# A change to a kernel

A Trainium2 kernel in raw Bass. Each change is traced through the code before it is run; then its result is given, and at the end why.

## The kernel

This version passes the check below. Parts that the changes do not touch are left out, as marked.

~~~python
import itertools
from contextlib import ExitStack
import numpy as np
import concourse.bass as bass
from concourse import mybir
LAYERS = 4
CH = 16
BLK = 128
PAIR = 2 * CH
SUB = 4
RANGE = 64
WROWS = 2
WIDE = PAIR * WROWS
COLS = BLK // WIDE
CHUNKS = RANGE // WROWS
REGIONS = CHUNKS // COLS
BANK_REGIONS = 4
MARKS = 2
DATA = PAIR * SUB
EIGHT = 2 * DATA + MARKS * COLS
VW = RANGE // SUB // 2 * EIGHT
QUAD = 4
V_SLOTS = 2 * QUAD
ROWS = 6 * CH
FEATS = 5 * CH
EPS = 1e-5
U_, V_, E_, B_, P_, Q_ = (slice(CH * k, CH * k + CH) for k in range(6))
(D_DIA, D_GAM, D_TRACE, D_RHO, D_TOTAL, R_DIA, SWAP, R_GAM, SAME, S_DIA, S_GAM, ALL_TRACE, R_RHO, S_RHO,
 ALL_TOTAL) = range(15)
def quads(n):
# ... lines 31 to 42 left out
        def left(xyz):
            x, y, z = xyz
            return (count[0] - x - y, count[1] - 3 + x, count[2] - z, count[3] - 6 + z + y)
# ... lines 46 to 50 left out
        for special, (r, use), (s, other) in ((tri[0], (2 * J, x), (2 * J + 1, 3 - x)),
                                              (rect, (2 * J, y), (2 * K + 1, 3 - y)),
                                              (tri[1], (2 * K, z), (2 * K + 1, 3 - z))):
# ... lines 54 to 63 left out
def pair_tiles(n):
    return [tile for group in quads(n)[0] for tile in group]
def quad_ranges(n):
    return [list(dict.fromkeys(piece[2] for tile in group for piece in tile)) for group in quads(n)[0]]
def strips(n):
    groups = n // SUB
    out = [[(0, 0, 0, n)]]
    for q in range(1, groups // 2):
        out.append([(0, q, SUB * q, n - SUB * q), (n - SUB * q, groups - q, n - SUB * q, SUB * q)])
    return out + [[(0, groups // 2, n // 2, n // 2)]]
def lay_out(x):
# ... lines 75 to 77 left out
    tiles = pair_tiles(n)
# ... lines 79 to 82 left out
    for t, tile in enumerate(tiles):
        for lo, hi, r, J, half in tile:
# ... lines 85 to 87 left out
            for h, a in enumerate((x, xt)):
# ... lines 89 to 92 left out
                for e in range(2):
                    at = first_of[e] + h * CH * SUB
                    v[t, lo:hi, :, at:at + CH * SUB] = blk[:, :, e].reshape(hi - lo, RANGE // SUB // 2, CH * SUB)
    z = np.zeros((len(strips(n)), SUB, 2, CH, n), np.float32)
    for q, strip in enumerate(strips(n)):
        for at, g, j, width in strip:
            for h, a in enumerate((x, xt)):
                z[q, :, h, :, at:at + width] = a[:, SUB * g:SUB * g + SUB, j:j + width].transpose(1, 0, 2)
    v = v.reshape(len(tiles) // 2, 2, BLK, VW).transpose(0, 2, 1, 3)
    return np.ascontiguousarray(v).reshape(len(tiles) // 2, BLK, 2 * VW), *as_units(z.reshape(len(strips(n)), BLK, n))
def as_units(z):
    count, _, n = z.shape
    twos = z[:count - 1].reshape(count // 2, 2, BLK, n).transpose(0, 2, 1, 3)
    return np.ascontiguousarray(twos).reshape(count // 2, BLK, 2 * n), np.ascontiguousarray(z[count - 1, :, 0:n // 2])
def put_back(twos_out, half_out, diag_out, n):
    count = len(strips(n))
    o = np.zeros((count, BLK, n), np.float32)
# ... lines 110 to 127 left out
    v_sub = part % WROWS * COLS + part // WIDE
# ... lines 129 to 137 left out
    def gram_place(first, weight):
        m = np.zeros((BLK, FEATS))
        m[:, first:first + CH] = (v_chan[:, None] == np.arange(CH)) * -weight[:, None] / n
        return m
    def channel_spread(first, weight):
        m = np.zeros((FEATS, BLK))
        m[first:first + CH] = own_chan.T * weight / 2
        return m
# ... lines 146 to 177 left out
def build(nc, n, v, twos, half, dia, dia_pair, weights, biases, const_f32, twos_out, half_out, out_dia, where):
    F32 = mybir.dt.float32
    ALU, ACT, AX = mybir.AluOpType, mybir.ActivationFunctionType, mybir.AxisListType
# ... lines 181 to 183 left out
    per_block = BLK // SUB
    tiles = pair_tiles(n)
    spans = quad_ranges(n)
    _, late_block, late_quads = quads(n)
    todo = strips(n)
    half_strip = len(todo) - 1
    units = [(2 * d, 2 * d + 1) for d in range(half_strip // 2)]
    units.insert(4, (half_strip,))
    units.insert(13, units.pop(10))
    order = [(u, k, q) for u, unit in enumerate(units) for k, q in enumerate(unit)]
    BANK = min(512, n)
    banks = n // BANK
    quarter = n // 4
    ctx = ExitStack()
    with ctx:
        def sb(name, shape, dt=F32):
            return ctx.enter_context(nc.sbuf_tensor(name, shape, dt))
        def sem(name):
            return ctx.enter_context(nc.semaphore(name))
        Z_OWN = 13
        early = sb("early", [BLK, V_SLOTS * VW])
        ring_own = sb("ring_own", [BLK, Z_OWN, n])
        vbuf = early[:, :].rearrange("p (s w) -> p s w", s=V_SLOTS)
        f2 = early[0:FEATS, 0:n]
        own_twos = (Z_OWN - 1) // 2
        spread = ring_own[:, 2 * own_twos - 1, :].rearrange("p (g a) -> p g a", a=SUB)
        after = min(V_SLOTS * VW // n, 8) // 2
        reuse = after - 1
        TWOS = own_twos + after
# ... lines 213 to 215 left out
        def home(u):
            if units[u] == (half_strip,):
                return half_buf, TWOS, 0
            d = units[u][0] // 2
            return two_buf[d % TWOS], d % TWOS, d // TWOS
        def strip_buf(u, k):
            return home(u)[0] if units[u] == (half_strip,) else home(u)[0][:, k * n:(k + 1) * n]
        const = sb("const", [BLK, const_f32.shape[1]])
        col_sum = sb("col_sum", [BLK, nb, PAIR])
        row_sum = sb("row_sum", [BLK, groups])
# ... lines 226 to 232 left out
        f1 = sb("f1", [BLK, nb, FEATS])
        gram_own = sb("gram_own", [BLK, PAIR])
        dia_in = sb("dia_in", [BLK, nb, CH])
        dia_cov = sb("dia_cov", [FEATS, FEATS])
# ... lines 237 to 240 left out
        state = sb("state", [ROWS, FEATS + 1])
        state_t = sb("state_t", [FEATS, ROWS])
        mean_row = sb("mean_row", [1, ROWS])
        m80 = sb("m80", [1, 2, FEATS])
        m_col = sb("m_col", [FEATS, 1])
        normed = sb("normed", [97, FEATS + 1])
        feat_sum = sb("feat_sum", [BLK, 3 * CH])
        rs = sb("rs", [BLK, 2, FEATS])
        phi = sb("phi", [FEATS, FEATS])
        prod = sb("prod", [ROWS, FEATS])
        col = sb("col", [ROWS, 8])
# ... lines 252 to 273 left out
        ps = ctx.enter_context(nc.psum_tensor("ps", [BLK, 8, 512], F32))
        def regions(q):
            half = ps[:, q % 2 * 4:q % 2 * 4 + 4, 0:BANK_REGIONS * (WIDE + MARKS)]
            return half.rearrange("p b (m w) -> p b m w", m=BANK_REGIONS)
        late = slice(late_block * per_block, (late_block + 1) * per_block)
        dia_acc = ps[0:FEATS, 0, 512 - FEATS:512]
        def c(name):
            rows, at, width = where[name]
            return const[0:rows, at:at + width]
        ident, sub = c("ident"), c("sub")
        def chunk(s, k, marked):
            eight, odd = divmod(k // COLS, 2)
            at = DATA if odd and marked else DATA + MARKS * COLS if odd else 0
            wide = WIDE + MARKS if marked else WIDE
            first = s * VW + eight * EIGHT + at
            return early[:, first:first + wide * COLS].rearrange("p (e b) -> p e b", b=COLS)[:, :, k % COLS]
        def pairs_of(s):
            got = vbuf[:, s]
            return bass.AP(got.tensor, got.offset, [list(got.ap[0]), [SUB, PAIR], [EIGHT, RANGE // SUB // 2],
                                                    [DATA + MARKS * COLS, 2], [1, SUB]])
        v_in = [sem(f"v_in{s}") for s in range(V_SLOTS // 2)]
        z_in = [sem(f"z_in{s}") for s in range(TWOS + 1)]
        z_out = [sem(f"z_out{s}") for s in range(TWOS + 1)]
        const_in, dia_loaded, weights_in = sem("const_in"), sem("dia_loaded"), sem("weights_in")
        dia_scaled, dia_multiplied, dia_cov_done = sem("dia_scaled"), sem("dia_multiplied"), sem("dia_cov_done")
        gram_done, summed, sum_added = sem("gram_done"), sem("summed"), sem("sum_added")
        gram_staged, gram_added, rows_added = sem("gram_staged"), sem("gram_added"), sem("rows_added")
        spread_early, spread_late = sem("spread_early"), sem("spread_late")
        rs_done, ones_done = sem("rs_done"), sem("ones_done")
        place_done, matrices_in, beta_done = sem("place_done"), sem("matrices_in"), sem("beta_done")
        pool_own, dve_own = sem("pool_own"), sem("dve_own")
        to_pe, from_pe = sem("to_pe"), sem("from_pe")
        f2_ready, f2_done, root_in, root_out = sem("f2_ready"), sem("f2_done"), sem("root_in"), sem("root_out")
        terms_ready, col_term_done, row_term_done = sem("terms_ready"), sem("col_term_done"), sem("row_term_done")
        mixed, finished = sem("mixed"), sem("finished")
        dia_ready, dia_taken, dia_out = sem("dia_ready"), sem("dia_taken"), sem("dia_out")
        block = ctx.enter_context(nc.Block())
        @block.sync
        def _(sp):
            def load(u):
                buf, s, _ = home(u)
                sp.dma_start(buf, half if s == TWOS else twos[units[u][0] // 2]).then_inc(z_in[s], 16)
            for layer in range(LAYERS):
                sp.dma_start(wt[:, layer], weights[layer].rearrange("k c o -> c k o")).then_inc(weights_in, 16)
                sp.dma_start(bias_sb[:, layer], biases[layer].rearrange("(z k) -> z k", z=1)).then_inc(weights_in, 16)
            for t in range(0, len(tiles), 2):
                s = t % V_SLOTS
                if t >= V_SLOTS:
                    sp.wait_ge(gram_done, t - V_SLOTS + 2)
                    sp.wait_ge(summed, t - V_SLOTS + 2)
                sp.dma_start(early[:, s * VW:(s + 2) * VW], v[t // 2]).then_inc(v_in[s // 2], 16)
                if t == V_SLOTS - 2:
                    sp.dma_start(const[:, :], const_f32).then_inc(const_in, 16)
                    sp.dma_start(dia2[:, :, :], dia_pair).then_inc(dia_loaded, 16)
                    sp.dma_start(dia_in[:, :, :], dia).then_inc(dia_loaded, 16)
            sp.wait_ge(matrices_in, 16 * 13)
            sp.wait_ge(dia_cov_done, 1)
            for u in range(own_twos):
                load(u)
            sp.wait_ge(gram_done, len(tiles))
            sp.wait_ge(summed, len(tiles))
            for u in range(own_twos + 1, own_twos + 1 + reuse):
                load(u)
            sp.wait_ge(from_pe, 1)
            load(own_twos)
            for u in range(own_twos + 1 + reuse, len(units)):
                _, s, turn = home(u)
                if turn == 0 and s >= own_twos + reuse:
                    sp.wait_ge(col_term_done, banks)
                    sp.wait_ge(row_term_done, 1)
                    sp.wait_ge(dia_ready, 1)
                if turn:
                    sp.wait_ge(z_out[s], 16 * turn)
                load(u)
            for s in range(TWOS):
                sp.wait_ge(z_out[s], 16 * len(range(s, half_strip // 2, TWOS)))
            sp.wait_ge(z_out[TWOS], 16)
            sp.wait_ge(dia_out, 16 * 4)
        @block.gpsimd
        def _(pool):
            own = [0]
            def link(ins):
                own[0] += 1
                ins.then_inc(pool_own, 1)
                pool.wait_ge(pool_own, own[0])
            def add_quad(q):
                got = stage[:, q % 2].rearrange("p (m e) w -> p m e w", e=2)
                total = gram_all[:, :, 0:WIDE].rearrange("p (m e) w -> p m e w", e=2)
                pool.wait_ge(gram_staged, q + 1)
                if q:
                    pool.wait_ge(rows_added, q)
                for k, r in enumerate(spans[q]):
                    rows = row_sum[:, r * REGIONS:(r + 1) * REGIONS].rearrange("p (m e) -> p m e", e=2)
                    for e in range(2):
                        last = nc.gpsimd.tensor_tensor(rows[:, :, e], rows[:, :, e],
                                                       got[:, :, e, k if e else WIDE + k], ALU.add)
                last.then_inc(rows_added, 1)
                if q == len(spans) - 1:
                    pool.wait_ge(rows_added, len(spans))
                    pool.wait_ge(matrices_in, 16 * 13)
                    nc.gpsimd.tensor_tensor(spread[:, late], row_sum[:, late].unsqueeze(2).to_broadcast([BLK, per_block, SUB]),
                                            c("v_sub").unsqueeze(1).to_broadcast([BLK, per_block, SUB]),
                                            ALU.mult).then_inc(spread_late, 1)
                if q:
                    pool.wait_ge(gram_added, q)
                for e in range(2):
                    at = MARKS if e else 0
                    last = nc.gpsimd.tensor_tensor(total[:, :, e], total[:, :, e], got[:, :, e, at:at + WIDE], ALU.add)
                last.then_inc(gram_added, 1)
            link(nc.gpsimd.memset(gram_all[:, :, :], 0.0))
            link(nc.gpsimd.memset(col_sum[:, :, :], 0.0))
            link(nc.gpsimd.memset(row_sum[:, :], 0.0))
            pool.wait_ge(weights_in, 16 * 2 * LAYERS)
            coefs, mean_coefs = place
            def w(k):
                return wt[:, :, k, :]
            def put(dst, a, b, op=ALU.add):
                link(nc.gpsimd.tensor_tensor(dst, a, b, op))
            def neg(dst, a):
                link(nc.gpsimd.tensor_scalar(dst, a, -1.0, None, ALU.mult))
            link(nc.gpsimd.memset(coefs, 0.0))
            link(nc.gpsimd.memset(mean_coefs, 0.0))
            UR, VR, ER, BR, PR, QR = range(6)
# ... lines 397 to 424 left out
            mb = mean_coefs
            def more(rb, cols, a, op=ALU.add):
                put(mb[:, :, rb, cols], mb[:, :, rb, cols], a, op)
            for rb, r, s_ in ((UR, R_RHO, S_RHO), (VR, R_GAM, S_GAM), (ER, R_DIA, S_DIA)):
# ... lines 429 to 443 left out
            own[0] += 1
            nc.gpsimd.tensor_tensor(mb[:, :, BR, E_], mb[:, :, BR, E_], td, ALU.subtract).then_inc(pool_own, 1)
            pool.wait_ge(pool_own, own[0])
            nc.gpsimd.memset(col[:, 7:8], 0.0).then_inc(place_done, 1)
            for t, tile in enumerate(tiles):
                pool.wait_ge(summed, t + 1)
                if t:
                    pool.wait_ge(sum_added, t)
                blocks = list(dict.fromkeys(piece[3] for piece in tile))
                for J in blocks:
# ... lines 454 to 459 left out
            add_quad(len(spans) - 1)
            pool.wait_ge(gram_added, len(spans))
            left = REGIONS // 2
            while left:
# ... lines 464 to 469 left out
            nc.gpsimd.tensor_tensor(rs[:, 0, 3 * CH:4 * CH], gram_own[:, 0:CH], gram_own[:, CH:], ALU.add)
            nc.gpsimd.tensor_tensor(rs[:, 1, 4 * CH:], gram_own[:, 0:CH], gram_own[:, CH:], ALU.subtract).then_inc(rs_done, 1)
            nc.gpsimd.memset(ones, 1.0).then_inc(ones_done, 1)
        @block.scalar
        def _(act):
            for q in range(len(spans)):
                act.wait_ge(gram_done, QUAD * (q + 1))
                if q >= 2:
                    act.wait_ge(gram_added, q - 1)
                nc.scalar.activation(stage[:, q % 2].rearrange("p (b m) w -> p b m w", m=BANK_REGIONS),
                                     regions(q), ACT.Copy).then_inc(gram_staged, 1)
                if q == 1:
                    act.wait_ge(dia_multiplied, 1)
                    nc.scalar.activation(dia_cov[:, :], dia_acc, ACT.Copy).then_inc(dia_cov_done, 1)
                if q == 5:
                    act.wait_ge(place_done, 1)
                if 5 <= q < 17:
                    m, rb = divmod(q - 5, 6)
                    dst = (step_m, step_mean)[m]
                    act.dma_start(dst[rb * CH:(rb + 1) * CH], place[m][:, :, rb, :]).then_inc(matrices_in, 16)
                if q == 17:
                    act.wait_ge(beta_done, 1)
                    act.dma_start(step_mean[96:97], brow[:, :, :]).then_inc(matrices_in, 16)
                if q == max(len(spans) - 2, 17):
                    act.wait_ge(matrices_in, 16 * 13)
                    act.wait_ge(rows_added, len(spans) - late_quads)
                    for a in range(SUB):
                        for first, end in [p for p in ((0, late.start), (late.stop, groups)) if p[0] < p[1]]:
                            last = nc.scalar.activation(spread[:, first:end, a], row_sum[:, first:end], ACT.Copy,
                                                        scale=c("v_sub")[:, a:a + 1])
                    last.then_inc(spread_early, 1)
            def root(layer):
                act.wait_ge(root_in, layer + 1)
                nc.scalar.activation(col[:, 4:5], col[:, 3:4], ACT.Sqrt).then_inc(root_out, 1)
            root(0)
            act.wait_ge(f2_ready, 1)
            for b in range(banks):
                last = nc.scalar.activation(f2[:, b * BANK:(b + 1) * BANK], ps[0:FEATS, 4 + b, 0:BANK], ACT.Copy,
                                            scale=c("feat_scale"))
            last.then_inc(f2_done, 1)
            for layer in range(1, LAYERS):
                root(layer)
            for b in range(banks):
                act.wait_ge(terms_ready, 2 + b)
                nc.scalar.activation(col_term[:, b * BANK:(b + 1) * BANK], ps[:, 4 + b, 0:BANK],
                                     ACT.Copy).then_inc(col_term_done, 1)
            for p, (u, k, q) in enumerate(order):
                buf, s, _ = home(u)
                if k == len(units[u]) - 1:
                    act.wait_ge(finished, p + 1)
                    act.dma_start(half_out if s == TWOS else twos_out[units[u][0] // 2], buf).then_inc(z_out[s], 16)
                if q == half_strip:
                    act.wait_ge(dia_taken, 1)
                    for m in range(4):
                        act.dma_start(out_dia[m], dia_sb[32 * m:32 * m + CH, :]).then_inc(dia_out, 16)
        @block.vector
        def _(dve):
            own = [0]
            def link(ins):
                own[0] += 1
                ins.then_inc(dve_own, 1)
                dve.wait_ge(dve_own, own[0])
            tt = nc.vector.tensor_tensor
            for t in range(len(tiles)):
                s = t % V_SLOTS
                dve.wait_ge(v_in[s // 2], 16 * (t // V_SLOTS + 1))
                if t >= sums:
                    dve.wait_ge(sum_added, t - sums + 1)
                nc.vector.tensor_reduce(
                    part_sum[:, t % sums],
                    pairs_of(s), AX.XYZ, ALU.add).then_inc(summed, 1)
                if t == 4:
                    dve.wait_ge(const_in, 16)
                    dve.wait_ge(dia_loaded, 32)
                    tt(dia2s[:, :, :], dia2[:, :, :], c("dia_scale").unsqueeze(1).to_broadcast([BLK, nb, FEATS]),
                       ALU.mult).then_inc(dia_scaled, 1)
                    nc.vector.tensor_copy(f1[:, :, 2 * CH:3 * CH], dia_in[:, :, :])
                    nc.vector.tensor_reduce(feat_sum[:, 2 * CH:], dia_in[:, :, :].rearrange("p b c -> p c b"), AX.X, ALU.add)
                    nc.vector.tensor_copy(state[:, 0:FEATS], c("state"))
                    link(nc.vector.tensor_copy(state_t[:, :], c("state_t")))
                if t == 8:
                    dve.wait_ge(weights_in, 16 * 2 * LAYERS)
                    link(nc.vector.tensor_reduce(beta[:, :], bias_sb[:, :, :], AX.X, ALU.add))
                    link(nc.vector.memset(brow[:, :, :], 0.0))
                    nc.vector.tensor_copy(brow[:, :, 0:4 * CH],
                                          beta[:, :].unsqueeze(2).to_broadcast([1, LAYERS, 4 * CH])).then_inc(beta_done, 1)
                    link(nc.vector.memset(rs[:, :, :], 0.0))
                    link(nc.vector.memset(normed[:, :], 0.0))
                    nc.vector.memset(normed[96:97, FEATS:FEATS + 1], 1.0)
                    nc.vector.memset(m80[:, :, :], 0.0)
                    link(nc.vector.memset(mean_row[:, :], 0.0))
                if t == 12:
                    dve.wait_ge(dia_cov_done, 1)
                    link(tt(dia_cov[:, :], dia_cov[:, :], c("blocks"), ALU.mult))
            dve.wait_ge(matrices_in, 16 * 13)
            dve.wait_ge(sum_added, len(tiles))
            dve.wait_ge(from_pe, 1)
            by_row = ps[:, 0, 0:nb * PAIR].rearrange("p (b c) -> p b c", c=PAIR)
            nc.vector.scalar_tensor_tensor(f1[:, :, 0:CH], col_sum[:, :, CH:], 1.0 / n, by_row[:, :, 0:CH],
                                           ALU.mult, ALU.add)
            link(nc.vector.scalar_tensor_tensor(f1[:, :, CH:2 * CH], col_sum[:, :, 0:CH], 1.0 / n, by_row[:, :, CH:],
                                                ALU.mult, ALU.add))
            nc.vector.tensor_reduce(feat_sum[:, 0:2 * CH], f1[:, :, 0:2 * CH].rearrange("p b c -> p c b"), AX.X,
                                    ALU.add).then_inc(to_pe, 1)
            dve.wait_ge(to_pe, 1)
            dve.wait_ge(from_pe, 2)
            mean = ps[:, 2, 0:3 * CH]
            link(tt(f1[:, :, 0:3 * CH], f1[:, :, 0:3 * CH], mean.unsqueeze(1).to_broadcast([BLK, nb, 3 * CH]),
                    ALU.subtract))
            tt(f1[:, :, 3 * CH:4 * CH], f1[:, :, 0:CH], f1[:, :, CH:2 * CH], ALU.add)
            tt(f1[:, :, 4 * CH:], f1[:, :, 0:CH], f1[:, :, CH:2 * CH], ALU.subtract).then_inc(to_pe, 1)
            for k in range(2):
                nc.vector.tensor_copy(mean_row[:, 2 * k * CH:2 * (k + 1) * CH].rearrange("p (r c) -> p r c", r=2),
                                      mean[0:1, 2 * k * CH:(2 * k + 1) * CH].unsqueeze(1).to_broadcast([1, 2, CH]))
            nc.vector.tensor_copy(m80[:, 0, 3 * CH:4 * CH], mean[0:1, 0:CH])
            nc.vector.tensor_scalar(m80[:, 1, 3 * CH:4 * CH], mean[0:1, 0:CH], 2.0 * n, None,
                                    ALU.mult).then_inc(to_pe, 1)
            dve.wait_ge(from_pe, 3)
            nc.vector.tensor_copy(state[:, FEATS:], ps[0:ROWS, 0, 0:1])
            nc.vector.tensor_copy(m_col[:, :], ps[0:FEATS, 0, 1:2])
            link(tt(phi[:, :], ps[0:FEATS, 3, 0:FEATS], c("block_scale"), ALU.mult))
            tt(phi[:, :], phi[:, :], dia_cov[:, :], ALU.add).then_inc(to_pe, 1)
            pe_in, pe_out = 4, 3
            for layer in range(LAYERS):
                dve.wait_ge(from_pe, pe_out + 1)
                link(tt(col[:, 0:1], state[:, FEATS:], ps[0:ROWS, 0, 0:1], ALU.subtract))
                link(tt(col[:, 1:2], col[:, 0:1], col[:, 0:1], ALU.mult))
                link(tt(prod[:, :], state[:, 0:FEATS], ps[0:ROWS, 1, 0:FEATS], ALU.mult))
                nc.vector.tensor_reduce(col[:, 2:3], prod[:, :], AX.X, ALU.add).then_inc(to_pe, 1)
                dve.wait_ge(from_pe, pe_out + 2)
                nc.vector.tensor_scalar(col[:, 3:4], ps[0:ROWS, 2, 0:1], EPS, None, ALU.add).then_inc(root_in, 1)
                dve.wait_ge(root_out, layer + 1)
                link(nc.vector.reciprocal(col[:, 5:6], col[:, 4:5]))
                link(tt(col[:, 2:3], col[:, 5:6], col[:, 5:6], ALU.mult))
                link(tt(col[:, 2:3], col[:, 2:3], col[:, 3:4], ALU.mult))
                link(nc.vector.tensor_scalar(col[:, 2:3], col[:, 2:3], -0.5, 1.5, ALU.mult, ALU.add))
                link(tt(col[:, 5:6], col[:, 5:6], col[:, 2:3], ALU.mult))
                nc.vector.tensor_scalar(normed[0:ROWS, 0:FEATS], state[:, 0:FEATS], col[:, 5:6], None, ALU.mult)
                tt(normed[0:ROWS, FEATS:], col[:, 0:1], col[:, 5:6], ALU.mult).then_inc(to_pe, 1)
                dve.wait_ge(from_pe, pe_out + 3)
                tt(state[:, :], state[:, :], ps[0:ROWS, 3, 0:FEATS + 1], ALU.add)
                tt(mean_row[:, :], mean_row[:, :], ps[0:1, 2, 256:256 + ROWS], ALU.add)
                tt(state_t[:, :], state_t[:, :], ps[0:FEATS, 0, 256:256 + ROWS], ALU.add).then_inc(to_pe, 1)
                pe_in, pe_out = pe_in + 3, pe_out + 3
            dve.wait_ge(to_pe, pe_in)
            tt(coef[:, 3], state_t[:, V_], state_t[:, P_], ALU.subtract)
            link(tt(coef[:, 4], state_t[:, U_], state_t[:, P_], ALU.subtract))
# ... lines 617 to 619 left out
            nc.vector.tensor_copy(coef_t[:, :, :], coef[:, 0:2].rearrange("f h c -> f (h c)").unsqueeze(1).to_broadcast(
                [FEATS, SUB, PAIR])).then_inc(to_pe, 1)
            dve.wait_ge(from_pe, pe_out + 1)
            link(tt(krow[:, :], mean_row[:, U_], ps[0:1, 2, 0:CH], ALU.subtract))
            nc.vector.tensor_copy(k_all.rearrange("z (r c) -> z r c", c=CH),
                                  krow[:, :].unsqueeze(1).to_broadcast([1, BLK // CH, CH])).then_inc(to_pe, 1)
            tt(mixer[:, :, :], ps[:, 0, 0:PAIR].unsqueeze(1).to_broadcast([BLK, SUB, PAIR]),
               sub.unsqueeze(2).to_broadcast([BLK, SUB, PAIR]), ALU.mult).then_inc(to_pe, 1)
            dve.wait_ge(terms_ready, 1)
            link(nc.vector.tensor_copy(k_col[:, :], ps[:, 2, 64:65]))
            nc.vector.tensor_scalar(row_term[:, :], ps[:, 3, 0:groups], k_col[:, :], None, ALU.add).then_inc(row_term_done, 1)
            dve.wait_ge(row_term_done, 1)
            dve.wait_ge(col_term_done, banks)
            for p, (u, k, q) in enumerate(order):
                buf, first = strip_buf(u, k), 4 * (p % 2)
                acc = ps[:, first:first + banks, 0:BANK]
                dve.wait_ge(mixed, p + 1)
                for at, g, j, width in todo[q]:
                    done = 0
                    while done < width:
# ... lines 640 to 649 left out
                        else:
# ... lines 651 to 654 left out
                            done += piece
                ins.then_inc(finished, 1)
                if q == half_strip:
                    dve.wait_ge(dia_ready, 1)
                    for m in range(4):
                        last = nc.vector.tensor_copy(dia_sb[32 * m:32 * m + CH, :],
                                                     ps[32 * m:32 * m + CH, first + 3, 0:quarter])
                    last.then_inc(dia_taken, 1)
        @block.tensor
        def _(pe):
            mm = nc.tensor.matmul
            def quad(parity, turn):
                for slot in range(QUAD * parity, QUAD * parity + QUAD):
                    opens, closes = slot % QUAD == 0, slot % QUAD == QUAD - 1
                    if slot % 2 == 0:
                        pe.wait_ge(v_in[slot // 2], 16 * (turn + 1))
                    for k in range(CHUNKS):
                        m, lane = k // COLS, k % COLS * WIDE
                        last = mm(regions(parity)[lane:lane + WIDE, m // BANK_REGIONS, m % BANK_REGIONS],
                                  chunk(slot, k, False), chunk(slot, k, True),
                                  start=opens and m % BANK_REGIONS == 0,
                                  stop=closes and m % BANK_REGIONS == BANK_REGIONS - 1)
                    last.then_inc(gram_done, 1)
            quad(0, 0)
            quad(1, 0)
            pe.wait_ge(gram_staged, 1)
            pe.wait_ge(dia_scaled, 1)
            for b in range(nb):
                last = mm(dia_acc, dia2s[:, b], dia2[:, b], start=b == 0, stop=b == nb - 1)
            last.then_inc(dia_multiplied, 1)
            pe.wait_ge(dia_cov_done, 1)
            with pe.Fori(1, len(spans) // 2) as turn:
                pe.wait_ge(gram_staged, 2 * turn - 1)
                quad(0, turn)
                pe.wait_ge(gram_staged, 2 * turn)
                quad(1, turn)
            moving = const[:, 0:256].bitcast(mybir.dt.bfloat16)
            def spin(count, bank):
                for _ in range(count):
                    mm(ps[:, bank, 0:512], moving[:, 0:BLK], moving, start=True, stop=True)
            def by_rows(b):
                for h in range(2):
                    first = b * per_block + h * per_block // 2
                    last = mm(ps[64 * h:64 * h + 64, 0, b * PAIR:(b + 1) * PAIR],
                              spread[:, first:first + per_block // 2].rearrange("p g a -> p (g a)"),
                              c("pair"), start=True, stop=True)
                return last
            one = ident[0:1, 0:1]
            pe.wait_ge(gram_staged, len(spans) - 1)
            pe.wait_ge(spread_early, 1)
            for b in range(nb):
                if b != late_block:
                    by_rows(b)
            spin(3, 1)
            pe.wait_ge(spread_late, 1)
            by_rows(late_block).then_inc(from_pe, 1)
            spin(6, 1)
            pe.wait_ge(to_pe, 1)
            mm(ps[:, 2, 0:3 * CH], c("mean"), feat_sum[:, :], start=True, stop=True).then_inc(from_pe, 1)
            spin(9, 1)
            pe.wait_ge(to_pe, 2)
            cov = ps[0:FEATS, 3, 0:FEATS]
            for b in range(nb):
                mm(cov, f1[:, b], f1[:, b], start=b == 0, stop=False)
            pe.wait_ge(to_pe, 3)
            mm(ps[0:ROWS, 0, 0:1], mean_row[:, :], one, start=True, stop=True)
            mm(ps[0:FEATS, 0, 1:2], m80[:, 0], one, start=True, stop=True)
            mm(cov, m80[:, 1], m80[:, 0], start=False, stop=False)
            pe.wait_ge(rs_done, 1)
            mm(cov, c("gram_p"), rs[:, 0], start=False, stop=False)
            mm(cov, c("gram_q"), rs[:, 1], start=False, stop=True).then_inc(from_pe, 1)
            spin(3, 1)
            pe_in = 4
            for layer in range(LAYERS):
                if layer > 1:
                    spin(3, 7)
                pe.wait_ge(to_pe, pe_in)
                mm(ps[0:ROWS, 0, 0:1], c("centre"), state[:, FEATS:], start=True, stop=True)
                mm(ps[0:ROWS, 1, 0:FEATS], state_t[:, :], phi[:, :], start=True, stop=True).then_inc(from_pe, 1)
                if layer == 1:
                    pe.wait_ge(f2_done, 1)
                if layer:
                    spin(3, 7)
                pe.wait_ge(to_pe, pe_in + 1)
                mm(ps[0:ROWS, 2, 0:1], c("energy"), col[:, 2:3], start=True, stop=False)
                mm(ps[0:ROWS, 2, 0:1], c("energy_mean"), col[:, 1:2], start=False, stop=True).then_inc(from_pe, 1)
                if layer:
                    spin(9, 7)
                else:
                    pe.wait_ge(gram_staged, len(spans))
                    for b in range(nb):
                        last = nc.tensor.transpose(ps[0:FEATS, 4 + b * BLK // BANK, b * BLK % BANK:b * BLK % BANK + BLK],
                                                   f1[:, b], ident)
                    last.then_inc(f2_ready, 1)
                pe.wait_ge(to_pe, pe_in + 2)
                mm(ps[0:ROWS, 3, 0:FEATS], step_m[0:ROWS, layer], normed[0:ROWS, 0:FEATS], start=True, stop=True)
                mm(ps[0:ROWS, 3, FEATS:FEATS + 1], step_mean[:, layer], normed[:, FEATS:], start=True, stop=True)
                mm(ps[0:1, 2, 256:256 + ROWS], normed[:, FEATS:], step_mean[:, layer], start=True, stop=True)
                mm(ps[0:FEATS, 0, 256:256 + ROWS], normed[0:ROWS, 0:FEATS], step_m[0:ROWS, layer],
                   start=True, stop=True).then_inc(from_pe, 1)
                pe_in += 3
            spin(3, 7)
            pe.wait_ge(to_pe, pe_in)
            mm(ps[0:1, 2, 0:CH], m_col[:, :], state_t[:, P_], start=True, stop=True)
            mm(ps[:, 0, 0:CH], c("spread_p"), state_t[:, P_], start=True, stop=False)
            mm(ps[:, 0, 0:CH], c("spread_q"), state_t[:, Q_], start=False, stop=True)
            mm(ps[:, 0, CH:PAIR], c("spread_p"), state_t[:, P_], start=True, stop=False)
            mm(ps[:, 0, CH:PAIR], c("spread_nq"), state_t[:, Q_], start=False, stop=True).then_inc(from_pe, 1)
            pe.wait_ge(to_pe, pe_in + 1)
            by_sub = f2.rearrange("f (g a) -> f g a", a=SUB)
            for a in range(SUB):
                mm(ps[PAIR * a:PAIR * a + PAIR, 3, 0:groups], coef[:, 1:3].rearrange("f h c -> f (h c)"), by_sub[:, :, a],
                   start=True, stop=True)
            pe.wait_ge(to_pe, pe_in + 2)
            mm(ps[:, 2, 64:65], k_all, one, start=True, stop=True).then_inc(terms_ready, 1)
            for b in range(banks):
                mm(ps[:, 4 + b, 0:BANK], coef_t[:, :, :].rearrange("f a m -> f (a m)"), f2[:, b * BANK:(b + 1) * BANK],
                   start=True, stop=True).then_inc(terms_ready, 1)
            pe.wait_ge(to_pe, pe_in + 3)
            for p, (u, k, q) in enumerate(order):
                buf, first = strip_buf(u, k), 4 * (p % 2)
                _, s, turn = home(u)
                width = sum(s_[3] for s_ in todo[q])
                if p == 0:
                    pe.wait_ge(row_term_done, 1)
                elif p == 1:
                    pe.wait_ge(col_term_done, banks)
                else:
                    pe.wait_ge(finished, p - 1)
                    if order[p - 2][2] == half_strip:
                        pe.wait_ge(dia_taken, 1)
                pe.wait_ge(z_in[s], 16 * (turn + 1))
                for at in range(0, width, BANK):
                    piece = min(BANK, width - at)
# ... lines 789 to 791 left out
                if q == half_strip:
                    pe.wait_ge(ones_done, 1)
                    for m in range(4):
                        dst = ps[32 * m:32 * m + CH, first + 3, 0:quarter]
# ... lines 796 to 798 left out
def kernel(x, **inputs):
# ... lines 800 to 803 left out
    def dram(name, a):
        arrays[name] = a
        aps[name] = nc.dram_tensor(name, a.shape, mybir.dt.from_np(a.dtype), kind="ExternalInput").ap()
        return aps[name]
# ... lines 808 to 824 left out
    twos_out = nc.dram_tensor("out", twos_in.shape, mybir.dt.float32, kind="ExternalOutput").ap()
    half_out = nc.dram_tensor("half_out", half_in.shape, mybir.dt.float32, kind="ExternalOutput").ap()
    out_dia = nc.dram_tensor("out_dia", (4, CH, n // 4), mybir.dt.float32, kind="ExternalOutput").ap()
# ... lines 828 to 831 left out
~~~

## The check

Each version is built for the chip and then run in the instruction-level simulator with its race detector on. The run must end, and the outputs must be finite and agree with the reference within bounds. A version can fail by a data race, a semaphore race, a deadlock, NaN or inf, wrong values, a read of memory that it has not written, or a refusal by the build. The simulator fills memory that was never written with NaN and refuses most reads of bytes that still belong to an earlier tile.

## Change 1, to the kernel above

~~~diff
--- before.py
+++ after.py
@@ -21,6 +21,7 @@
 VW = RANGE // SUB // 2 * EIGHT
 QUAD = 4
 V_SLOTS = 2 * QUAD
+SINGLES = 3
 ROWS = 6 * CH
 FEATS = 5 * CH
 EPS = 1e-5
@@ -98,8 +99,7 @@
         for at, g, j, width in strip:
             for h, a in enumerate((x, xt)):
                 z[q, :, h, :, at:at + width] = a[:, SUB * g:SUB * g + SUB, j:j + width].transpose(1, 0, 2)
-    v = v.reshape(len(tiles) // 2, 2, BLK, VW).transpose(0, 2, 1, 3)
-    return np.ascontiguousarray(v).reshape(len(tiles) // 2, BLK, 2 * VW), *as_units(z.reshape(len(strips(n)), BLK, n))
+    return v.reshape(len(tiles), BLK, VW), *as_units(z.reshape(len(strips(n)), BLK, n))
 def as_units(z):
     count, _, n = z.shape
     twos = z[:count - 1].reshape(count // 2, 2, BLK, n).transpose(0, 2, 1, 3)
@@ -189,7 +189,6 @@
     half_strip = len(todo) - 1
     units = [(2 * d, 2 * d + 1) for d in range(half_strip // 2)]
     units.insert(4, (half_strip,))
-    units.insert(13, units.pop(10))
     order = [(u, k, q) for u, unit in enumerate(units) for k, q in enumerate(unit)]
     BANK = min(512, n)
     banks = n // BANK
@@ -291,15 +290,14 @@
             got = vbuf[:, s]
             return bass.AP(got.tensor, got.offset, [list(got.ap[0]), [SUB, PAIR], [EIGHT, RANGE // SUB // 2],
                                                     [DATA + MARKS * COLS, 2], [1, SUB]])
-        v_in = [sem(f"v_in{s}") for s in range(V_SLOTS // 2)]
+        v_in = [sem(f"v_in{s}") for s in range(V_SLOTS)]
         z_in = [sem(f"z_in{s}") for s in range(TWOS + 1)]
         z_out = [sem(f"z_out{s}") for s in range(TWOS + 1)]
         const_in, dia_loaded, weights_in = sem("const_in"), sem("dia_loaded"), sem("weights_in")
         dia_scaled, dia_multiplied, dia_cov_done = sem("dia_scaled"), sem("dia_multiplied"), sem("dia_cov_done")
         gram_done, summed, sum_added = sem("gram_done"), sem("summed"), sem("sum_added")
         gram_staged, gram_added, rows_added = sem("gram_staged"), sem("gram_added"), sem("rows_added")
-        spread_early, spread_late = sem("spread_early"), sem("spread_late")
-        rs_done, ones_done = sem("rs_done"), sem("ones_done")
+        spread_early, rs_done, ones_done = sem("spread_early"), sem("rs_done"), sem("ones_done")
         place_done, matrices_in, beta_done = sem("place_done"), sem("matrices_in"), sem("beta_done")
         pool_own, dve_own = sem("pool_own"), sem("dve_own")
         to_pe, from_pe = sem("to_pe"), sem("from_pe")
@@ -316,13 +314,12 @@
             for layer in range(LAYERS):
                 sp.dma_start(wt[:, layer], weights[layer].rearrange("k c o -> c k o")).then_inc(weights_in, 16)
                 sp.dma_start(bias_sb[:, layer], biases[layer].rearrange("(z k) -> z k", z=1)).then_inc(weights_in, 16)
-            for t in range(0, len(tiles), 2):
-                s = t % V_SLOTS
+            for t in range(len(tiles)):
                 if t >= V_SLOTS:
-                    sp.wait_ge(gram_done, t - V_SLOTS + 2)
-                    sp.wait_ge(summed, t - V_SLOTS + 2)
-                sp.dma_start(early[:, s * VW:(s + 2) * VW], v[t // 2]).then_inc(v_in[s // 2], 16)
-                if t == V_SLOTS - 2:
+                    sp.wait_ge(gram_done, t - V_SLOTS + 1)
+                    sp.wait_ge(summed, t - V_SLOTS + 1)
+                sp.dma_start(vbuf[:, t % V_SLOTS], v[t]).then_inc(v_in[t % V_SLOTS], 16)
+                if t == V_SLOTS - 1:
                     sp.dma_start(const[:, :], const_f32).then_inc(const_in, 16)
                     sp.dma_start(dia2[:, :, :], dia_pair).then_inc(dia_loaded, 16)
                     sp.dma_start(dia_in[:, :, :], dia).then_inc(dia_loaded, 16)
@@ -343,10 +340,10 @@
                     sp.wait_ge(row_term_done, 1)
                     sp.wait_ge(dia_ready, 1)
                 if turn:
-                    sp.wait_ge(z_out[s], 16 * turn)
+                    sp.wait_ge(z_out[s], 16 * (turn + (s < SINGLES)))
                 load(u)
             for s in range(TWOS):
-                sp.wait_ge(z_out[s], 16 * len(range(s, half_strip // 2, TWOS)))
+                sp.wait_ge(z_out[s], 16 * (len(range(s, half_strip // 2, TWOS)) + (s < SINGLES)))
             sp.wait_ge(z_out[TWOS], 16)
             sp.wait_ge(dia_out, 16 * 4)
         @block.gpsimd
@@ -368,12 +365,6 @@
                         last = nc.gpsimd.tensor_tensor(rows[:, :, e], rows[:, :, e],
                                                        got[:, :, e, k if e else WIDE + k], ALU.add)
                 last.then_inc(rows_added, 1)
-                if q == len(spans) - 1:
-                    pool.wait_ge(rows_added, len(spans))
-                    pool.wait_ge(matrices_in, 16 * 13)
-                    nc.gpsimd.tensor_tensor(spread[:, late], row_sum[:, late].unsqueeze(2).to_broadcast([BLK, per_block, SUB]),
-                                            c("v_sub").unsqueeze(1).to_broadcast([BLK, per_block, SUB]),
-                                            ALU.mult).then_inc(spread_late, 1)
                 if q:
                     pool.wait_ge(gram_added, q)
                 for e in range(2):
@@ -515,7 +506,10 @@
                                      ACT.Copy).then_inc(col_term_done, 1)
             for p, (u, k, q) in enumerate(order):
                 buf, s, _ = home(u)
-                if k == len(units[u]) - 1:
+                if u < SINGLES:
+                    act.wait_ge(finished, p + 1)
+                    act.dma_start(twos_out[q // 2][:, k * n:(k + 1) * n], strip_buf(u, k)).then_inc(z_out[s], 16)
+                elif k == len(units[u]) - 1:
                     act.wait_ge(finished, p + 1)
                     act.dma_start(half_out if s == TWOS else twos_out[units[u][0] // 2], buf).then_inc(z_out[s], 16)
                 if q == half_strip:
@@ -532,7 +526,7 @@
             tt = nc.vector.tensor_tensor
             for t in range(len(tiles)):
                 s = t % V_SLOTS
-                dve.wait_ge(v_in[s // 2], 16 * (t // V_SLOTS + 1))
+                dve.wait_ge(v_in[s], 16 * (t // V_SLOTS + 1))
                 if t >= sums:
                     dve.wait_ge(sum_added, t - sums + 1)
                 nc.vector.tensor_reduce(
@@ -561,7 +555,10 @@
                 if t == 12:
                     dve.wait_ge(dia_cov_done, 1)
                     link(tt(dia_cov[:, :], dia_cov[:, :], c("blocks"), ALU.mult))
+            dve.wait_ge(rows_added, len(spans))
             dve.wait_ge(matrices_in, 16 * 13)
+            tt(spread[:, late], row_sum[:, late].unsqueeze(2).to_broadcast([BLK, per_block, SUB]),
+               c("v_sub").unsqueeze(1).to_broadcast([BLK, per_block, SUB]), ALU.mult).then_inc(to_pe, 1)
             dve.wait_ge(sum_added, len(tiles))
             dve.wait_ge(from_pe, 1)
             by_row = ps[:, 0, 0:nb * PAIR].rearrange("p (b c) -> p b c", c=PAIR)
@@ -571,7 +568,7 @@
                                                 ALU.mult, ALU.add))
             nc.vector.tensor_reduce(feat_sum[:, 0:2 * CH], f1[:, :, 0:2 * CH].rearrange("p b c -> p c b"), AX.X,
                                     ALU.add).then_inc(to_pe, 1)
-            dve.wait_ge(to_pe, 1)
+            dve.wait_ge(to_pe, 2)
             dve.wait_ge(from_pe, 2)
             mean = ps[:, 2, 0:3 * CH]
             link(tt(f1[:, :, 0:3 * CH], f1[:, :, 0:3 * CH], mean.unsqueeze(1).to_broadcast([BLK, nb, 3 * CH]),
@@ -585,11 +582,11 @@
             nc.vector.tensor_scalar(m80[:, 1, 3 * CH:4 * CH], mean[0:1, 0:CH], 2.0 * n, None,
                                     ALU.mult).then_inc(to_pe, 1)
             dve.wait_ge(from_pe, 3)
+            tt(phi[:, :], ps[0:FEATS, 3, 0:FEATS], c("block_scale"), ALU.mult)
             nc.vector.tensor_copy(state[:, FEATS:], ps[0:ROWS, 0, 0:1])
-            nc.vector.tensor_copy(m_col[:, :], ps[0:FEATS, 0, 1:2])
-            link(tt(phi[:, :], ps[0:FEATS, 3, 0:FEATS], c("block_scale"), ALU.mult))
+            link(nc.vector.tensor_copy(m_col[:, :], ps[0:FEATS, 0, 1:2]))
             tt(phi[:, :], phi[:, :], dia_cov[:, :], ALU.add).then_inc(to_pe, 1)
-            pe_in, pe_out = 4, 3
+            pe_in, pe_out = 5, 3
             for layer in range(LAYERS):
                 dve.wait_ge(from_pe, pe_out + 1)
                 link(tt(col[:, 0:1], state[:, FEATS:], ps[0:ROWS, 0, 0:1], ALU.subtract))
@@ -600,12 +597,12 @@
                 nc.vector.tensor_scalar(col[:, 3:4], ps[0:ROWS, 2, 0:1], EPS, None, ALU.add).then_inc(root_in, 1)
                 dve.wait_ge(root_out, layer + 1)
                 link(nc.vector.reciprocal(col[:, 5:6], col[:, 4:5]))
-                link(tt(col[:, 2:3], col[:, 5:6], col[:, 5:6], ALU.mult))
-                link(tt(col[:, 2:3], col[:, 2:3], col[:, 3:4], ALU.mult))
+                link(nc.vector.scalar_tensor_tensor(col[:, 2:3], col[:, 5:6], col[:, 5:6], col[:, 3:4], ALU.mult, ALU.mult))
                 link(nc.vector.tensor_scalar(col[:, 2:3], col[:, 2:3], -0.5, 1.5, ALU.mult, ALU.add))
-                link(tt(col[:, 5:6], col[:, 5:6], col[:, 2:3], ALU.mult))
-                nc.vector.tensor_scalar(normed[0:ROWS, 0:FEATS], state[:, 0:FEATS], col[:, 5:6], None, ALU.mult)
-                tt(normed[0:ROWS, FEATS:], col[:, 0:1], col[:, 5:6], ALU.mult).then_inc(to_pe, 1)
+                nc.vector.tensor_scalar(normed[0:ROWS, 0:FEATS], state[:, 0:FEATS], col[:, 5:6], col[:, 2:3],
+                                        ALU.mult, ALU.mult)
+                nc.vector.tensor_scalar(normed[0:ROWS, FEATS:], col[:, 0:1], col[:, 5:6], col[:, 2:3],
+                                        ALU.mult, ALU.mult).then_inc(to_pe, 1)
                 dve.wait_ge(from_pe, pe_out + 3)
                 tt(state[:, :], state[:, :], ps[0:ROWS, 3, 0:FEATS + 1], ALU.add)
                 tt(mean_row[:, :], mean_row[:, :], ps[0:1, 2, 256:256 + ROWS], ALU.add)
@@ -666,8 +663,7 @@
             def quad(parity, turn):
                 for slot in range(QUAD * parity, QUAD * parity + QUAD):
                     opens, closes = slot % QUAD == 0, slot % QUAD == QUAD - 1
-                    if slot % 2 == 0:
-                        pe.wait_ge(v_in[slot // 2], 16 * (turn + 1))
+                    pe.wait_ge(v_in[slot], 16 * (turn + 1))
                     for k in range(CHUNKS):
                         m, lane = k // COLS, k % COLS * WIDE
                         last = mm(regions(parity)[lane:lane + WIDE, m // BANK_REGIONS, m % BANK_REGIONS],
@@ -706,40 +702,41 @@
                 if b != late_block:
                     by_rows(b)
             spin(3, 1)
-            pe.wait_ge(spread_late, 1)
+            pe.wait_ge(to_pe, 1)
             by_rows(late_block).then_inc(from_pe, 1)
             spin(6, 1)
-            pe.wait_ge(to_pe, 1)
+            pe.wait_ge(to_pe, 2)
             mm(ps[:, 2, 0:3 * CH], c("mean"), feat_sum[:, :], start=True, stop=True).then_inc(from_pe, 1)
             spin(9, 1)
-            pe.wait_ge(to_pe, 2)
+            pe.wait_ge(to_pe, 3)
             cov = ps[0:FEATS, 3, 0:FEATS]
             for b in range(nb):
-                mm(cov, f1[:, b], f1[:, b], start=b == 0, stop=False)
-            pe.wait_ge(to_pe, 3)
+                mm(cov[0:64], f1[:, b, 0:64], f1[:, b], start=b == 0, stop=False)
+                mm(cov[64:FEATS], f1[:, b, 64:], f1[:, b], start=b == 0, stop=False)
+            pe.wait_ge(to_pe, 4)
             mm(ps[0:ROWS, 0, 0:1], mean_row[:, :], one, start=True, stop=True)
             mm(ps[0:FEATS, 0, 1:2], m80[:, 0], one, start=True, stop=True)
-            mm(cov, m80[:, 1], m80[:, 0], start=False, stop=False)
+            mm(cov[0:64], m80[:, 1, 0:64], m80[:, 0], start=False, stop=False)
             pe.wait_ge(rs_done, 1)
-            mm(cov, c("gram_p"), rs[:, 0], start=False, stop=False)
-            mm(cov, c("gram_q"), rs[:, 1], start=False, stop=True).then_inc(from_pe, 1)
+            mm(cov[0:64], c("gram_p")[:, 0:64], rs[:, 0], start=False, stop=True)
+            mm(cov[64:FEATS], c("gram_q")[:, 64:], rs[:, 1], start=False, stop=True).then_inc(from_pe, 1)
             spin(3, 1)
-            pe_in = 4
+            pe_in = 5
             for layer in range(LAYERS):
-                if layer > 1:
+                if layer == 1:
+                    pe.wait_ge(f2_done, 1)
+                if layer:
                     spin(3, 7)
                 pe.wait_ge(to_pe, pe_in)
                 mm(ps[0:ROWS, 0, 0:1], c("centre"), state[:, FEATS:], start=True, stop=True)
                 mm(ps[0:ROWS, 1, 0:FEATS], state_t[:, :], phi[:, :], start=True, stop=True).then_inc(from_pe, 1)
-                if layer == 1:
-                    pe.wait_ge(f2_done, 1)
                 if layer:
                     spin(3, 7)
                 pe.wait_ge(to_pe, pe_in + 1)
                 mm(ps[0:ROWS, 2, 0:1], c("energy"), col[:, 2:3], start=True, stop=False)
                 mm(ps[0:ROWS, 2, 0:1], c("energy_mean"), col[:, 1:2], start=False, stop=True).then_inc(from_pe, 1)
                 if layer:
-                    spin(9, 7)
+                    spin(8, 7)
                 else:
                     pe.wait_ge(gram_staged, len(spans))
                     for b in range(nb):
~~~

### Trace

1. Inventory, in diff order.
 - `SINGLES = 3` is new.
 - `lay_out` returns v as (tiles, BLK, VW), not in pairs of tiles.
 - `units.insert(13, units.pop(10))` goes, which changes load, compute and store order.
 - `v_in` becomes eight semaphores. `spread_late` disappears.
 - SP loads one tile per DMA with new `gram_done`/`summed` thresholds; the const load moves to t == 7.
 - The `z_out` waits gain `(s < SINGLES)`.
 - Pool loses the late `spread` product; DVE gains it, counted on `to_pe`.
 - Act stores units 0..2 strip by strip.
 - DVE's `v_in` index, `to_pe` counts, phi order and Newton step change.
 - PE: `v_in[slot]`, `to_pe` counts, `cov` (bank 3) split at partition 64, `f2_done` wait moved, spins on bank 7 altered.

2. Constants. COLS = 128/64 = 2, EIGHT = 256+4 = 260, VW = 8*260 = 2080, and eight slots hold 16640 floats. `own_twos` = 6. For n up to 2048, `after` = 4, `reuse` = 3 and TWOS = 10. The value of n is not printed.

3. Input ring. Tile t goes to slot t % 8. For t = 8, SP waits `gram_done` >= 1 and `summed` >= 1, meaning tile 0 has been multiplied and summed. For t = 15 the thresholds are 8, which is tile 7. PE increments `gram_done` on the last matmul of a slot, and the skill page on TensorE has matmuls complete in program order. DVE waits `v_in[s]` >= 16*(t//8+1), and PE waits 16*(turn+1). One load per semaphore is in flight, because the next is issued only after both consumers have passed. `v.reshape(len(tiles), BLK, VW)` indexed by `v[t]` is [128, 2080], the shape of `vbuf[:, t % V_SLOTS]`. The inner layout is the one the pairing merely transposed.

4. Could DVE at t == 4 stall for constants? `const_in` is loaded after the DMA at t = 7, and SP has no wait before t = 8. No cycle.

5. Order of units. After the insertion, u = 0..3 are d = 0..3, u = 4 is the half strip, and u = k is d = k-1 from 5 on. The SP prologue loads u 0..5 (d 0..4 and the half), then u 7..9 (d 6..8), then after `from_pe` u 6 (d 5, the home of `spread`). This is unchanged.
 u = 10 is now d = 9, slot 9, turn 0, and 9 >= 6+3, so SP waits `col_term_done`, `row_term_done` and `dia_ready`. Formerly three turn-1 loads came before it. Can SP be stuck here? `dia_ready` belongs to the half strip at p = 8, whose inputs u 0..4 are already loaded; its matmul lines are partly left out. PE needs nothing from u = 10 before then. No cycle.
 The same slot 9 is guarded by the same three waits, so the early-buffer overlap with `f2` stays covered.

6. Stores. For u = 0, `home` gives s = 0; k = 0 waits `finished` >= 1 and stores q = 0 into `twos_out[0][:, 0:n]`. k = 1 waits for 2 and stores columns n:2n. Both inputs are distinct column ranges, so DVE or PE working on strip 1 does not touch strip 0's store.
 `z_out[0]` reaches 32. The turn-1 load (u = 11, d = 10) waits 16*(1+1) = 32, the full count of both DMAs. Could a later store supply part of the 32? Its data comes from that load, so no. Turn 2 waits 48. Slot 3, with a single store, waits 16. The final wait adds one for s in 0..2, matching units 0, 1, 2 at d = 0, 1, 2. u = 4 is not below 3, so the half strip takes the elif branch.

7. Late `spread`. Waits removed from Pool: `rows_added` >= len(spans) and `matrices_in` >= 208. Both now stand on DVE before the product. `rows_added` gets one increment per `add_quad`, so len(spans) means the last row addition has completed. `c("v_sub")` was awaited by `const_in` at t == 4. Act writes only ranges outside `late`.
 If Pool scratch shares the ring, it precedes `place_done`, which Act awaited before the thirteen DMAs. PE reads late after `to_pe` >= 1 and early after `spread_early`. SP overwrites `spread` only after `from_pe` >= 1.
 Cycle? Pool's last `add_quad` needs Act staging and PE grams, and neither needs DVE beyond its tile loop, which DVE has finished. Pool's remaining `gram_added` wait does not lean on the removed block.

8. `to_pe` counts: spread 1, feat_sum 2, f1 3, m80 4, phi 5. PE waits 1, 2, 3, 4, then `pe_in` = 5. Layer 0: col energy 6, normed 7, state_t 8. PE waits 5, 6, 7, and layer 1 waits 8. After four layers both sides are at 17; coef_t 18, k_all 19, mixer 20 match `pe_in + 1..3`. DVE's own `wait_ge(to_pe, 2)` guards f1 against the feat_sum read. `from_pe` is unaltered at 1, 2, 3.

9. `cov` split. Outputs are partitions 0..63 (M = 64) and 64..79 (M = 16), starting at 0 and 64, legal column tiles. Does the second start=True clear the first group's bits? The skill page on PSUM gives the cleared region as bank times written quadrants: quadrants 0-1 against quadrant 2. They are disjoint, so both accumulate. K is 128 for both, the same rows, and bank 3 gets no other start meanwhile.

10. Dropped contributions. `m80[:, 1]` is zero outside 48..63, so rows 64..79 lose nothing. `gram_place` fills just one 16-column stretch. The calls giving `first` for gram_p and gram_q are left out. `rs[:, 0]` is filled in 3*CH:4*CH and `rs[:, 1]` in 4*CH:, so the products pair with columns 48..63 and 64..79 if the features match, as a symmetric covariance needs. With that, the skipped halves add zeros. The last matmul's `from_pe` comes after all of them.

11. phi. The first `tt(phi)` has no link, then a copy, then a linked m_col copy. Is the second `tt(phi)` a stale read? The wait is on the completion of a later DVE instruction in a strict FIFO, and two ops intervene. It is ordered. `state` and `m_col` are both covered by the phi increment for PE.

12. Newton. Before: r*r, times v, then -0.5x+1.5, then r times that. Now `scalar_tensor_tensor` gives (r*r)*v into col 2, linked; then the affine, linked; then state*r*y and col0*r*y. The same algebra. The two pointer scalars are both fp32, the same dtype as the skill page on VectorE asks, and all start at partition 0. PE's read of col 2 ended before `from_pe` at pe_out+2. Column 5 is no longer updated, and the next layer rewrites it by reciprocal before use.

13. Spins. At layer 1 PE waits `f2_done` before the first `spin(3, 7)`; Act's read of bank 4+b is finished by then. Act needs `root(0)` and `f2_ready`, both reached in layer 0, so it cannot hang. DVE in these layers reads banks 0..3 only, so bank 7 does not collide. `spin(8, 7)` is only shorter.

14. Weighing. No fault was found. The riskiest new access is PE's late read of `spread`, now written by DVE, closed by `pe.wait_ge(to_pe, 1)` and by `dve.wait_ge(rows_added, len(spans))`. Next is the `cov` split, resting on unseen columns of gram_p and gram_q. The forecast is that the version passes.

Verdict before the run: it passes the check (chance of passing: 89 in 100).

### Result

The version passed the check. It also gave the right result on a Trainium2 chip.

## Why change 1 passed

A near version failed with a data race:

~~~text
PsumBankConflict: PSUM bank conflict (core 0): PE WRITE(ps) and the earlier DVE READ(ps) both use PSUM bank 0, partitions 0-31, and nothing orders them: the earlier instruction is DVE instruction #293 and engine PE is only synchronized with DVE instructions through #292.
Prior Instruction I-3889 : DVE TensorCopy out=[dt.float32@m_col_set:[[1, 80], [1, 1]]] in=[dt.float32@ps_set+1:[[4096, 80], [1, 1]]] 
Current Instruction I-5822 :  PE Matmult wait:S[to_pe]>=5 out=[dt.float32@ps_set:[[4096, 96], [1, 1]]] in=[dt.float32@state_set+80:[[81, 96], [1, 1]], dt.float32@const_set+891:[[1547, 96], [1, 96]]] start_tensor_calc=True stop_tensor_calc=True tile_size=(128, 128) tile_position=(0, 0) 
~~~

From that version to this one:

~~~diff
--- before.py
+++ after.py
@@ -584,7 +584,7 @@
             dve.wait_ge(from_pe, 3)
             tt(phi[:, :], ps[0:FEATS, 3, 0:FEATS], c("block_scale"), ALU.mult)
-            link(nc.vector.tensor_copy(state[:, FEATS:], ps[0:ROWS, 0, 0:1]))
+            nc.vector.tensor_copy(state[:, FEATS:], ps[0:ROWS, 0, 0:1])
+            link(nc.vector.tensor_copy(m_col[:, :], ps[0:FEATS, 0, 1:2]))
             tt(phi[:, :], phi[:, :], dia_cov[:, :], ALU.add).then_inc(to_pe, 1)
-            nc.vector.tensor_copy(m_col[:, :], ps[0:FEATS, 0, 1:2])
             pe_in, pe_out = 5, 3
             for layer in range(LAYERS):
~~~

The tightest place is the end of the `dve.wait_ge(from_pe, 3)` block. There DVE copies `ps[0:ROWS, 0, 0:1]` and `ps[0:FEATS, 0, 1:2]` out of bank 0. PE's first layer matmul then writes `ps[0:ROWS, 0, 0:1]` in that bank, after `pe.wait_ge(to_pe, pe_in)` with `pe_in` = 5.

The fifth `to_pe` increment sits on the second `tt(phi[:, :], ...)`. In the passing version `link(nc.vector.tensor_copy(m_col[:, :], ps[0:FEATS, 0, 1:2]))` stands before it. Both bank 0 reads are therefore over when the count reaches 5. The same link also orders the first write of `phi` before the add that reads it.

The near version issued the `m_col` copy after that increment. The message names it: DVE #293 reads `ps_set+1`, while PE with `S[to_pe]>=5` is synchronized only through #292. That fits #292 being the phi add.

The read uses column 1 and the matmul writes column 0, so no bytes overlap. The deciding rule is in the message (bank 0, partitions 0-31, nothing orders them). The Trainium skill's PSUM page agrees: two engines must be kept apart per bank and 32-partition quadrant, not per address.

The trace in hindsight. The forecast was right. Step 11 decided it: the phi add follows the linked `m_col` copy, so "`state` and `m_col` are both covered by the phi increment for PE". Step 8 supplies the matching count, phi at 5. Step 11 did not name the bank 0 reuse by the layer matmul, although its fact closes it.

Recounted: `to_pe` goes 5, then 17 after four layers, then 18, 19, 20; `z_out[0]` reaches 32 before the turn-1 load.

Step 10 rested on left-out columns of `gram_p` and `gram_q`, and step 7 on the unseen place of Pool's scratch. The pass supports both for the checked run. The chip gave the right result too.

To carry over. When copies out of PSUM are reordered around the instruction that signals PE, check that every read of the bank PE writes next, other columns included, is complete before that increment.
